# A change to a kernel

A Trainium2 kernel in raw Bass. Each change is traced through the code before it is run; then its result is given, and at the end why.

## The inputs

From the reference program:

~~~python
kernel_name = 'mk_xattn_ffn_d1_seqx_r4_8eb517'
~~~

The reference program's inputs, by name, type and shape:

~~~text
x: float32 [16, 256, 256]
ctx_1024: float32 [16, 256, 256]
L0_xattn_Wq1: float32 [256, 512]
L0_xattn_Wk1: float32 [256, 512]
L0_xattn_Wv1: float32 [256, 512]
L0_xattn_Wk2: float32 [256, 512]
L0_xattn_Wv2: float32 [256, 512]
L0_xattn_Wo: float32 [512, 256]
L0_xattn_bo: float32 [256]
L0_ffn_shared_w1: float32 [512, 256]
L0_ffn_shared_w2: float32 [256, 512]
L0_ffn_expert_w1: float32 [8, 512, 256]
L0_ffn_expert_w2: float32 [8, 256, 512]
L0_ffn_router_w: float32 [8, 256]
L0_ffn_ln_gamma: float32 [256]
L0_ffn_ln_beta: float32 [256]
~~~

## The kernel

This version passes the check below. Parts that the changes do not touch are left out, as marked.

~~~python
from contextlib import ExitStack
import concourse.bass as bass
from concourse import mybir
F32 = mybir.dt.float32
F16 = mybir.dt.float16
F32R = mybir.dt.float32r
I32 = mybir.dt.int32
U32 = mybir.dt.uint32
ALU = mybir.AluOpType
ACT = mybir.ActivationFunctionType
AX = mybir.AxisListType
P = 128
B, T, D = 16, 256, 256
HEADS, DH = 8, 64
INNER = HEADS * DH
KEYS = 2 * T
DC = D // P
IC = INNER // P
# ... lines 19 to 25 stand in the diff
QSCALE = DH ** -0.5
HSCALE = 16.0
RSCALE = 64.0
TILES = B * TB
# ... lines 30 to 38 stand in the diff
TAIL_AT = {0: OT0, 1: WO0, 3: OT1, 4: WO1, 7: HT, 9: ROUTER, 10: UP0, 11: UP1, 14: DOWN}
TAIL = 9
SHARED_Q = 2
PREP = 3
def xattn_ffn(nc, x, ctx_in, wq1, wk1, wv1, wk2, wv2, wo, bo, sw1, sw2, ew1, ew2, router_w, gamma, beta, out):
    rows = nc.dram_tensor("rows", [B * T, 2 * D], F32, kind="Internal").ap()
    with ExitStack() as ctx:
        def sb(name, shape, dt):
            return ctx.enter_context(nc.sbuf_tensor(name, shape, dt))
        def bank(name):
            return ctx.enter_context(nc.psum_tensor(name, [P, 512], F32))
# ... lines 50 to 52 left out
        ident16 = sb("ident16", [P, P], F16)
        ones = sb("ones", [P, P], F32)
# ... lines 55 to 57 left out
        WQ, WK1, WV1, WK2, WV2 = range(5)
        w_hi = sb("w_hi", [P, 5, DC, INNER], F32R)
        w_lo = sb("w_lo", [P, 5, DC, INNER], F32R)
# ... lines 61 to 67 left out
        shared_row = sb("shared_row", [P, D], F32)
        gb = sb("gb", [P, 2, DC], F32)
        bo_row = sb("bo_row", [P, D], F32)
        small = sb("small", [P, D], F32)
        rw_hi = sb("rw_hi", [P, DC, E], F16)
        rw_lo = sb("rw_lo", [P, DC, E], F16)
        x_in = sb("x_in", [P, TB, D], F32)
        c_in = sb("c_in", [P, TB, D], F32)
        x1 = sb("x1", [P, TB, D], F32)
# ... lines 77 to 80 left out
        xt_hi = sb("xt_hi", [P, DC, KEYS], F32R)
        xt_lo = sb("xt_lo", [P, DC, KEYS], F32R)
        q_stage = [sb(f"q_stage{i}", [P, 2, 2, T], F16) for i in range(2)]
# ... lines 84 to 90 stand in the diff
        w_half = sb("w_half", [P, 2, FC], F32)
        above = sb("above", [P, 1024], F16)
        under = sb("under", [P, 1024], F16)
        probs = [sb(f"probs{i}", [P, KEYS], F32) for i in range(2)]
# ... lines 95 to 100 stand in the diff
        ot_lo = sb("ot_lo", [P, IC, P], F32R)
        xb = sb("xb", [P, TB, D], F32)
        x2 = sb("x2", [P, TB, D], F32)
# ... lines 104 to 107 left out
        row = sb("row", [P, TB, 2 * D], F32)
        ht = sb("ht", [P, DC, T], F32)
        ht_hi = sb("ht_hi", [P, DC, T], F16)
        ht_lo = sb("ht_lo", [P, DC, T], F16)
        logits = sb("logits", [P, TILES, E], F32)
        th = sb("th", [P, 2, T], F32)
        gate = [sb(f"gate{i}", [P, 2, T], F32) for i in range(2)]
        g_hi = sb("g_hi", [P, FC, T], F16)
# ... lines 116 to 123 stand in the diff
        small_in = sem("small_in")
        rw_in = sem("rw_in")
        gb_in = sem("gb_in")
# ... lines 127 to 133 left out
        c_loaded = sem("c_loaded")
# ... lines 135 to 140 left out
        f_hi = sem("f_hi")
        f_lo = sem("f_lo")
# ... lines 143 to 149 left out
        sign_ready = sem("sign_ready")
        tern_ready = sem("tern_ready")
        tern_moved = sem("tern_moved")
# ... lines 153 to 159 left out
        inv_ready = sem("inv_ready")
        normed = sem("normed")
# ... lines 162 to 212 left out
        def at_least(eng, s, value):
            if isinstance(value, int) and value <= 0:
                return
            eng.wait_ge(s, value)
        def slots(eng, body):
            for b in range(-1, 2):
                body(b, b % 2, (b + 1) // 2)
            with eng.Fori(1, B // 2 - 1) as i:
                body(i * 2, 0, i)
                body(i * 2 + 1, 1, i + 1)
            for b in range(B - 2, B + 1):
                body(b, b % 2, (b + 1) // 2)
        def is_static(b):
            return isinstance(b, int)
        def has_front(b):
            return not is_static(b) or b + 1 < B
        def has_attention(b):
            return not is_static(b) or 0 <= b < B
        def has_tail(b):
# ... lines 232 to 237 stand in the diff
                mm = nc.tensor.matmul(o, l, r, start=(n == 0), stop=(n == len(terms) - 1))
            return mm
        x_v = x.rearrange("b (t p) d -> b p t d", p=P)
        c_v = ctx_in.rearrange("b (t p) d -> b p t d", p=P)
        rows_v = rows.rearrange("(b t p) d -> b p t d", p=P, t=TB)
        ew1_v = ew1.rearrange("e (c p) d -> e p c d", p=P)
# ... lines 244 to 252 stand in the diff
        landing = [a.rearrange("p a b -> p (a b)").bitcast(F32) for a in landing]
        diag = probs[0][:, 0:2 * P].rearrange("p (c t) -> p c t", c=DC)
        score_e = probs[0][:, 0:TILES * E].rearrange("p (t e) -> p t e", e=E)
        hot = probs[0][:, TILES * E:2 * TILES * E].rearrange("p (t e) -> p t e", e=E)
        exps = probs[1][:, 0:TILES * E].rearrange("p (t e) -> p t e", e=E)
        incl = probs[1][:, TILES * E:2 * TILES * E].rearrange("p (t e) -> p t e", e=E)
# ... lines 259 to 269 left out
        slot_prob = th[:, 0, 96:96 + SLOTS]
# ... lines 271 to 285 left out
        tile_hot = w_raw[:, :].bitcast(F16)[:, 0:TILES * SLOTS].rearrange("p (t a) -> p t a", a=SLOTS)
        map_ids = q_st[1][:, :, :, :].rearrange("p a h t -> p (a h t)")[:, 0:TILES * 2 * SLOTS]\
            .rearrange("p (t g a) -> p t g a", g=2, a=SLOTS)
        map_probs = v_st[0][:, :, :, :, :].rearrange("p a b h t -> p (a b h t)")[:, 0:TILES * 2 * SLOTS]\
            .rearrange("p (t g a) -> p t g a", g=2, a=SLOTS)
        diag_all = k_st[1][:, :, :].rearrange("p a b -> p (a b)").bitcast(F32)
        row_scales = k_st[0][:, :, :].rearrange("p a b -> p (a b)").bitcast(F32)\
            .rearrange("p (e d) -> p e d", e=E)
        g_rows = [row[:, 0, :], row[:, 1, :], probs[0][:, :], probs[1][:, :]]
# ... lines 295 to 297 left out
        e_up = [x1[:, 0:2, :].rearrange("p a b -> p (a b)"), x2[:, 0:2, :].rearrange("p a b -> p (a b)")]
        e_tanh = [xb[:, :, :].rearrange("p a b -> p (a b)"), c_in[:, :, :].rearrange("p a b -> p (a b)")]
        e_gate = [o_sb[:, 0, :], o_sb[:, 1, :]]
# ... lines 301 to 306 stand in the diff
            sp.dma_start(x_in[:, :, :], x_v[0]).then_inc(x_loaded, 16)
            sp.dma_start(c_in[:, :, :], c_v[0]).then_inc(c_loaded, 16)
            for n, w in ((WV2, wv2), (WQ, wq1), (WK1, wk1), (WK2, wk2), (WV1, wv1)):
# ... lines 310 to 318 left out
            sp.wait_ge(tern_ready, 1)
# ... lines 320 to 322 left out
            def body(b, par, e):
                f, t, fp = b + 1, b - 1, 1 - par
                if has_front(b):
                    at_least(sp, tern_ready, f + SHARED_Q)
                    src = (ew1_v if fp == 0 else ew2_v)[bass.ds(e, 1)].rearrange("e p c d -> p (e c) d")
                    sp.dma_start(raw_up if fp == 0 else raw_down, src).then_inc(raw_loaded, 16)
                    if not is_static(b) or f + 1 < B:
                        nb = bass.ds(f + 1, 1)
                        sp.wait_ge(f_full, f * FRONT + SHARED_Q + FC_CTX + 1)
                        sp.dma_start(c_in[:, :, :], c_v[nb].rearrange("b p t d -> p (b t) d")).then_inc(c_loaded, 16)
                        sp.wait_ge(x1_ready, f + 1)
                        sp.dma_start(x_in[:, :, :], x_v[nb].rearrange("b p t d -> p (b t) d")).then_inc(x_loaded, 16)
                    for s in range(2):
                        sp.wait_ge(f_lo, f * SPLIT + Q0 + s + 1)
                        for odd in range(2):
                            for half in range(2):
                                sp.dma_start(q_st[fp][half * DH:(half + 1) * DH, 4 * s + odd:4 * s + odd + 3:2, :, :],
                                             q_stage[s][odd * DH:(odd + 1) * DH, :, :, :]).then_inc(q_stacked[s], 16)
                    for c in range(IC):
                        sp.wait_ge(f_lo, f * SPLIT + K0 + c + 1)
# ... lines 343 to 347 left out
                if has_tail(b):
# ... lines 349 to 353 left out
                    sp.dma_start(rows_v[bass.ds(t, 1)].rearrange("b p t d -> p (b t) d"), row[:, :, :])\
# ... lines 355 to 357 left out
        def _(pool):
            g = nc.gpsimd
            g.memset(ident[:, :], 0.0).then_inc(const_ready, 1)
            g.memset(ident16[:, :], 0.0).then_inc(const_ready, 1)
            g.memset(below16[:, :], 1.0).then_inc(const_ready, 1)
            g.memset(ones[:, :], 1.0).then_inc(const_ready, 1)
            g.memset(ones16[:, :], 1.0).then_inc(const_ready, 1)
            g.memset(minus_half[:, :], -0.5).then_inc(const_ready, 1)
            pool.wait_ge(const_ready, 6)
            for m in (ident, ident16):
                g.affine_select(out=m[:, :], in_=m[:, :], compare_op=ALU.not_equal, fill=1.0, base=0,
# ... lines 369 to 382 stand in the diff
                        pool.wait_ge(prep_free, PREP)
                    g.tensor_tensor(xb[:, :, :], xb[:, :, :], bo_row[:, :].unsqueeze(1).broadcast_to([P, TB, D]),
                                    ALU.add).then_inc(xb_ready, 1)
                    pool.wait_ge(ve2_ready, t + 1)
# ... lines 387 to 392 stand in the diff
                        g.tensor_tensor(gate[j][:, :, :], gate[j][:, :, :], sc, ALU.mult).then_inc(gated, 1)
                        pool.wait_ge(g_hi_ready, t * 2 + j + 1)
                        g.tensor_tensor(g_lo[:, 2 * j:2 * j + 2, :], gate[j][:, :, :], g_hi[:, 2 * j:2 * j + 2, :],
                                        ALU.subtract).then_inc(g_lo_ready, 1)
                    pool.wait_ge(shared_ready, t + 1)
                    g.tensor_tensor(row[:, :, 0:D], row[:, :, 0:D], x2[:, :, :], ALU.add).then_inc(r_ready, 1)
            slots(pool, body)
            pool.wait_ge(rows_stored, 16 * B)
# ... lines 401 to 416 left out
            def gather(a):
                if a >= RING:
                    pool.wait_ge(e_out, a - RING + 1)
                g.indirect_dma_start(out=g_rows[a % RING], out_offset=None, in_=rows,
                                     in_offset=bass.IndirectOffsetOnAxis(ap=slot_idx[:, a:a + 1], axis=0),
                                     bounds_check=B * T - 1, oob_is_err=False).then_inc(gathered[a % RING], 16)
            for a in range(RING):
                gather(a)
            for a in range(SLOTS):
# ... lines 426 to 428 left out
                g.tensor_tensor(e_res[a % 2], e_yv[a % 2], g_rows[a % RING][:, 0:D], ALU.add).then_inc(e_out, 1)
                pool.wait_ge(e_out, a + 1)
                g.indirect_dma_start(out=out, out_offset=bass.IndirectOffsetOnAxis(ap=slot_idx[:, a:a + 1], axis=0),
                                     in_=e_res[a % 2], in_offset=None,
                                     bounds_check=B * T - 1, oob_is_err=False).then_inc(stored[a % 2], 16)
# ... lines 434 to 438 left out
        def _(act):
            a_ = nc.scalar.activation
            for n in range(5):
                act.wait_ge(weights_in, 16 * 6)
# ... lines 443 to 460 stand in the diff
            a_(shared_row[:, :], TBK[:, 0:D], ACT.Copy).then_inc(prep_free, 1)
            act.wait_ge(gb_in, 32)
# ... lines 463 to 486 stand in the diff
                    act.wait_ge(t_full, t * TAIL + j + 1)
                    a_(ot_hi[:, :, :], TBK[:, :].rearrange("p (c t) -> p c t", c=IC), ACT.Copy)\
                        .then_inc(ot_hi_ready, 1)
                elif j == HT:
                    act.wait_ge(t_full, t * TAIL + j + 1)
                    for c in range(DC):
                        last = a_(ht[:, c, :], tb2[:, c, :], ACT.Identity, bias=gb[:, 1, c:c + 1], scale=gb[:, 0, c:c + 1])
                    last.then_inc(ht_ready, 1)
                    act.wait_ge(ht_ready, t + 1)
                    a_(ht_hi[:, :, :], ht[:, :, :], ACT.Copy).then_inc(h_hi_ready, 1)
                elif j == ROUTER:
                    act.wait_ge(t_full, t * TAIL + j + 1)
                    a_(logits[:, bass.ds(t * TB, TB), :], TBK[:, 0:TB * E].rearrange("p (t e) -> p t e", e=E),
                       ACT.Copy).then_inc(logits_ready, 1)
                elif j in (UP0, UP1):
                    act.wait_ge(t_full, t * TAIL + j + 1)
                    for c in range(2):
                        n = 2 * (j - UP0) + c
                        last = a_(th[:, c, :], tb2[:, c, :], ACT.Tanh, scale=half_up[:, n:n + 1])
                    last.then_inc(th_ready, 1)
            def body(b, par, e):
                for u in units_of(b):
                    g = b * UNITS + u
                    if has_front(b) and u - 1 in FRONT_AT:
                        front_hi(b, par, e, FRONT_AT[u - 1])
                    if has_tail(b) and u - 1 in TAIL_AT:
                        tail_act(b, TAIL_AT[u - 1])
                    if (has_attention(b) and not (is_static(b) and b == 0 and u == 0)) or (is_static(b) and b == B and u == 0):
                        act.wait_ge(pt_ready, g)
                        if not (is_static(b) and b == 0 and u < 3):
                            act.wait_ge(pv_done, g - 2)
                        a_(pt_hi[(u + 1) % 2][:, :, :], PT[(u + 1) % 2][:, :].rearrange("p (k i) -> p k i", k=KB),
                           ACT.Copy).then_inc(pt_hi_ready, 1)
                    if has_attention(b):
# ... lines 521 to 534 stand in the diff
                v = S[s][:, 0:DC * P].rearrange("p (c t) -> p c t", c=DC)
                if not (is_static(a) and a < 2):
                    act.wait_ge(e_ht_lo, a - 1)
                for c in range(DC):
                    last = a_(e_htf[s][:, c, :], v[:, c, :], ACT.Identity, bias=gb[:, 1, c:c + 1], scale=gb[:, 0, c:c + 1])
                last.then_inc(e_ht, 1)
                act.wait_ge(e_ht, a + 1)
                if not (is_static(a) and a < 2):
                    act.wait_ge(e_up_full, a - 1)
                a_(e_hth[s], e_htf[s], ACT.Copy).then_inc(e_ht_hi, 1)
            def tanh_and_hi(a, s):
                act.wait_ge(e_u, a + 1)
                a_(e_tanh[s], e_up[s], ACT.Tanh, scale=1.0 / HSCALE).then_inc(e_th, 1)
                act.wait_ge(e_g, a + 1)
                if not (is_static(a) and a < 2):
                    act.wait_ge(e_down_full, a - 1)
                a_(e_gh[s], e_gate[s], ACT.Copy).then_inc(e_g_hi, 1)
# ... lines 552 to 565 left out
        def _(dve):
            v = nc.vector
            for n in range(5):
                dve.wait_ge(w_hi_ready, n + 1)
                v.scalar_tensor_tensor(w_lo[:, n, :, :].rearrange("p c n -> p (c n)"), landing[n],
                                       QSCALE if n == WQ else 1.0,
                                       w_hi[:, n, :, :].rearrange("p c n -> p (c n)").bitcast(F32),
                                       ALU.mult, ALU.subtract).then_inc(w_lo_ready, 1)
            dve.wait_ge(w_hi_ready, 6)
            v.tensor_tensor(wo_lo[:, :, :], landing[5].rearrange("p (c n) -> p c n", c=IC),
                            wo_hi[:, :, :].bitcast(F32), ALU.subtract).then_inc(w_lo_ready, 1)
            def quantise(n, e, down, stage):
                cols, width = (DC, FW) if down else (FC, D)
                raw = raw_down if down else raw_up
                if stage == 0:
                    row_scale(n, e, cols, width, raw, down)
                    return
                if stage == 1:
                    dve.wait_ge(half_ready, n * 3 + 3)
                    at_least(dve, f_full, quant_job(n - 1))
                if stage < 3:
                    side = w_half[:, stage - 1, 0:cols].unsqueeze(2).broadcast_to([P, cols, 1024 // cols])
                    dst = (above, under)[stage - 1][:, :].rearrange("p (c d) -> p c d", c=cols)
                    v.tensor_tensor(dst, raw, side, ALU.is_gt if stage == 1 else ALU.is_lt).then_inc(sign_ready, 1)
                    return
                dve.wait_ge(sign_ready, n * 2 + 2)
                v.tensor_tensor(above[:, :], above[:, :], under[:, :], ALU.subtract).then_inc(tern_ready, 1)
            def row_scale(n, e, cols, width, raw, down):
                dve.wait_ge(raw_loaded, (n + 1) * 16)
                v.tensor_reduce(w_abs[:, 0:cols], raw, AX.X, ALU.add, apply_absolute_value=True).then_inc(abs_ready, 1)
                dve.wait_ge(abs_ready, n + 1)
                v.tensor_scalar(w_abs[:, 0:cols], w_abs[:, 0:cols], 1.0 / width, EPS, ALU.mult, ALU.max)\
                    .then_inc(scale_ready, 1)
                dve.wait_ge(scale_ready, n + 1)
                v.tensor_scalar(w_half[:, 0, 0:cols], w_abs[:, 0:cols], 0.5, None, ALU.mult).then_inc(half_ready, 1)
                v.tensor_scalar(w_half[:, 1, 0:cols], w_abs[:, 0:cols], -0.5, None, ALU.mult).then_inc(half_ready, 1)
                dst = (down_scale if down else up_scale)[:, bass.ds(e, 1), 0:cols].rearrange("p a c -> p (a c)")
                v.tensor_scalar(dst, w_abs[:, 0:cols], 1.0 / HSCALE if down else HSCALE / 2, None, ALU.mult)\
# ... lines 604 to 613 stand in the diff
            v.scalar_tensor_tensor(rw_lo[:, :, :].rearrange("p c e -> p (c e)"), TBK[:, 0:DC * E], RSCALE,
                                   rw_hi[:, :, :].rearrange("p c e -> p (c e)"), ALU.mult, ALU.subtract)\
                .then_inc(prep_free, 1)
            for stage in range(4):
                quantise(1, E, True, stage)
# ... lines 619 to 637 left out
            def normalise_front(b):
                f = b + 1
                dve.wait_ge(rs1_ready, f + 1)
                for i in range(TB):
                    last = v.tensor_scalar(x1[:, i, :], x_in[:, i, :], mv1[:, i, 0:1], rs1[:, i:i + 1],
                                           ALU.subtract, ALU.mult)
# ... lines 644 to 671 stand in the diff
                    .then_inc(normed, 1)
            def tail_dve(b, j):
                t = b - 1
                if j in (OT0, OT1):
                    dve.wait_ge(ot_hi_ready, t * 2 + (j == OT1) + 1)
                    v.tensor_tensor(ot_lo[:, :, :], TBK[:, :].rearrange("p (c t) -> p c t", c=IC),
                                    ot_hi[:, :, :].bitcast(F32), ALU.subtract).then_inc(ot_lo_ready, 1)
                elif j in (WO0, WO1):
                    i = int(j == WO1)
                    dve.wait_ge(t_full, t * TAIL + j + 1)
                    if i == 0:
                        dve.wait_ge(xb_ready, t + 1)
                        at_least(dve, r_ready, t)
                    v.tensor_tensor(x2[:, i, :], TBK[:, 0:D], xb[:, i, :], ALU.add).then_inc(x2_ready, 1)
                elif j in (UP0, UP1):
# ... lines 687 to 719 left out
            def body(b, par, e):
                for u in units_of(b):
                    g = b * UNITS + u
                    if has_attention(b):
                        dve.wait_ge(scores_ready, g + 1)
                        v.tensor_reduce(neg_max[:, u % 4:u % 4 + 1], S[u % 2][:, :], AX.X, ALU.max, negate=True)\
                            .then_inc(max_ready, 1)
                    if has_front(b) and u - 1 in FRONT_AT:
                        front_lo(b, par, FRONT_AT[u - 1])
                    if has_tail(b) and u - 1 in TAIL_AT:
                        tail_dve(b, TAIL_AT[u - 1])
                    if (has_attention(b) and not (is_static(b) and b == 0 and u == 0)) or (is_static(b) and b == B and u == 0):
                        s = (u + 1) % 2
                        dve.wait_ge(pt_hi_ready, g)
                        v.tensor_tensor(pt_lo[s][:, :, :], PT[s][:, :].rearrange("p (k i) -> p k i", k=KB),
                                        pt_hi[s][:, :, :], ALU.subtract).then_inc(pt_lo_ready, 1)
                    if u % 4 == 1 and ((has_attention(b) and not (is_static(b) and b == 0 and u == 1)) or
                                       (is_static(b) and b == B and u == 1)):
                        normalise_heads(b * 4 + u // 4 - 1, (u // 4 - 1) % 4)
                    if has_front(b):
                        if u == 0:
# ... lines 741 to 750 stand in the diff
                        if u == 7:
                            layernorm_tail(b)
# ... lines 753 to 765 left out
            dve.wait_ge(logits_ready, B)
# ... lines 767 to 828 left out
            def split_lo(a, s):
                dve.wait_ge(e_ht_hi, a + 1)
                v.tensor_tensor(e_htl[s], e_htf[s], e_hth[s], ALU.subtract).then_inc(e_ht_lo, 1)
            def gate_up(a, s):
                e = dve.value_load(tile_ei[0:1, bass.ds(a, 1)], min_val=0, max_val=E - 1)
                dve.wait_ge(e_up_full, a + 1)
                sc = up_scale[:, bass.ds(e, 1), :].rearrange("p a c -> p (a c)")
                v.tensor_tensor(e_up[s].rearrange("p (c t) -> p c t", c=FC),
                                PT[s][:, :].rearrange("p (c t) -> p c t", c=FC),
                                spread(sc, [P, FC, P], 2), ALU.mult).then_inc(e_u, 1)
                return e
            def gate_out(a, s):
# ... lines 841 to 843 left out
                v.tensor_tensor(e_gl[s], e_gate[s], e_gh[s], ALU.subtract).then_inc(e_g_lo, 1)
            def scale_out(a, s):
                e = dve.value_load(tile_ei[0:1, bass.ds(a, 1)], min_val=0, max_val=E - 1)
# ... lines 847 to 853 stand in the diff
                split_lo(a, 1)
                gate_up(a - 1, 0)
                gate_out(a - 1, 0)
                if not (is_static(a) and a < 2):
# ... lines 858 to 873 left out
            scale_out(SLOTS - 2, 0)
            scale_out(SLOTS - 1, 1)
# ... lines 876 to 896 stand in the diff
            pe.wait_ge(diag_ready, DC)
            pe.wait_ge(prep_free, 2)
            mm(TBK[:, 0:D], ones[:, :], diag[:, :, :], start=True, stop=True).then_inc(prep_full, 1)
            pe.wait_ge(prep_free, PREP)
# ... lines 901 to 938 stand in the diff
                g = b * UNITS + u
                ib, h = u // HEADS, u % HEADS
# ... lines 941 to 944 left out
                if not (is_static(b) and b == 0 and u < 2):
                    pe.wait_ge(probs_ready, g - 1)
                for k in range(2):
                    last = mm(S[u % 2][:, :], q_st[par][:, h, k, ib * P:(ib + 1) * P], k_st[par][:, h, :],
                              start=(k == 0), stop=(k == 1))
                last.then_inc(scores_ready, 1)
            def transpose_probs(g, s, ring):
                pe.wait_ge(probs_ready, g + 1)
                if ring:
                    pe.wait_ge(pt_lo_ready, g - 1)
                for k in range(KB):
                    last = nc.tensor.transpose(PT[s][:, k * P:(k + 1) * P], probs[s][:, k * P:(k + 1) * P], ident[:, :])
                last.then_inc(pt_ready, 1)
            def weigh_values(g, u, par, group, ring):
                h, k = u % HEADS, u // 4
# ... lines 960 to 966 stand in the diff
                    last = mm(o1, pt_lo[u % 2][:, jb, :], v_st[par][:, 0, jb, h, :], start=False, stop=(jb == KB - 1))
                last.then_inc(pv_done, 1)
            def tail_job(b, j):
# ... lines 970 to 974 left out
                at_least(pe, read, count)
                if j in (OT0, OT1):
                    i = int(j == OT1)
                    pe.wait_ge(normed, t * 4 + 2 * i + 2)
                    for c in range(IC):
                        last = nc.tensor.transpose(TBK[:, c * P:(c + 1) * P], o_sb[:, i, c * P:(c + 1) * P], ident[:, :])
                elif j in (WO0, WO1):
                    last = split_product(TBK[:, 0:D], [(ot_hi[:, c, :], ot_lo[:, c, :], wo_hi[:, c, :], wo_lo[:, c, :])
# ... lines 983 to 989 left out
                elif j == ROUTER:
                    pe.wait_ge(h_lo_ready, t + 1)
                    for i in range(TB):
                        tok = slice(i * P, (i + 1) * P)
                        last = split_product(TBK[:, i * E:(i + 1) * E],
                                             [(ht_hi[:, c, tok], ht_lo[:, c, tok], rw_hi[:, c, :], rw_lo[:, c, :])
                                              for c in range(DC)])
                elif j in (UP0, UP1):
                    for k in range(2):
                        n = 2 * (j - UP0) + k
                        for c in range(DC):
                            w = up16[:, E, c, n * P:(n + 1) * P]
                            mm(tb2[:, k, :], w, ht_hi[:, c, :], start=(c == 0), stop=False)
                            last = mm(tb2[:, k, :], w, ht_lo[:, c, :], start=False, stop=(c == DC - 1))
                else:
                    pe.wait_ge(g_lo_ready, t * 2 + 2)
                    for i in range(TB):
                        tok = slice(i * P, (i + 1) * P)
                        for c in range(FC):
                            mm(tb2[:, i, :], g_hi[:, c, tok], down16[:, E, c, :], start=(c == 0), stop=False)
                            last = mm(tb2[:, i, :], g_lo[:, c, tok], down16[:, E, c, :], start=False, stop=(c == FC - 1))
                last.then_inc(t_full, 1)
            def body(b, par, e):
                last_slot = is_static(b) and b == B
                for u in units_of(b):
                    g = b * UNITS + u
                    if (has_attention(b) and not (is_static(b) and b == 0 and u == 0)) or (last_slot and u == 0):
                        transpose_probs(g - 1, (u + 1) % 2, not (is_static(b) and g - 1 < 2))
                    if (has_attention(b) and not (is_static(b) and b == 0 and u < 2)) or (last_slot and u < 2):
                        pu = (u - 2) % UNITS
                        pp = par if u >= 2 else 1 - par
                        weigh_values(g - 2, pu, pp, b * 4 + (u - 2) // 4, not (is_static(b) and g - 2 < 8))
                    if u + 1 < UNITS and has_attention(b):
                        scores(b, par, u + 1)
                    elif u + 1 == UNITS and (not is_static(b) or b + 1 < B):
                        scores(b + 1, 1 - par, 0)
                    if has_tail(b) and u in TAIL_AT:
                        tail_job(b, TAIL_AT[u])
                    if has_front(b) and u in FRONT_AT:
                        front_job(b, par, FRONT_AT[u])
            slots(pe, body)
            pe.wait_ge(onehot_ready, 1)
            mm(S[0][:, 0:TILES * E], below16[:, :], hot16, start=True, stop=True)
            mm(S[1][:, 0:TILES * E], ones16[:, :], hot16, start=True, stop=True).then_inc(ranks_ready, 1)
# ... lines 1034 to 1040 stand in the diff
                for i in range(TILES):
                    last = mm(TBK[:, n * 2 * SLOTS:(n + 1) * 2 * SLOTS].rearrange("p (g a) -> p g a", g=2),
                              lane_hot[:, i, :], m[:, i, :, :], start=(i == 0), stop=(i == TILES - 1))
            last.then_inc(slots_ready, 1)
            pe.wait_ge(table_ready, 1)
            def rows_to_columns(a, s, k, n):
                pe.wait_ge(gathered[k], (n + 1) * 16)
                if not (is_static(a) and a < 2):
                    pe.wait_ge(e_ht, a - 1)
                for c in range(DC):
                    last = nc.tensor.transpose(S[s][:, c * P:(c + 1) * P], g_rows[k][:, D + c * P:D + (c + 1) * P],
                                               ident[:, :])
                last.then_inc(e_ht_full, 1)
            def up(a, s):
                e = pe.value_load(tile_ei[0:1, bass.ds(a, 1)], min_val=0, max_val=E - 1)
                pe.wait_ge(e_ht_lo, a + 1)
                if not (is_static(a) and a < 2):
                    pe.wait_ge(e_u, a - 1)
                for n in range(FC):
                    for c in range(DC):
                        w = up16[:, bass.ds(e, 1), c, n * P:(n + 1) * P].rearrange("p a f -> p (a f)")
                        o1 = PT[s][:, n * P:(n + 1) * P]
                        mm(o1, w, e_hth[s][:, c, :], start=(c == 0), stop=False)
                        last = mm(o1, w, e_htl[s][:, c, :], start=False, stop=(c == DC - 1))
                last.then_inc(e_up_full, 1)
            def down(a, s):
                e = pe.value_load(tile_ei[0:1, bass.ds(a, 1)], min_val=0, max_val=E - 1)
                pe.wait_ge(e_g_lo, a + 1)
                if not (is_static(a) and a < 2):
# ... lines 1070 to 1077 stand in the diff
                down(a - 2, 0)
                rows_to_columns(a, 0, k, n)
                up(a, 0)
                down(a - 1, 1)
# ... lines 1082 to 1090 left out
            down(SLOTS - 2, 0)
            down(SLOTS - 1, 1)
# ... lines 1093 to 1109 left out
~~~

## The check

Each version is built for the chip and then run in the instruction-level simulator with its race detector on. The run must end, and the outputs must be finite and agree with the reference within bounds. A version can fail by a data race, a semaphore race, a deadlock, NaN or inf, wrong values, a read of memory that it has not written, or a refusal by the build. The simulator fills memory that was never written with NaN and refuses most reads of bytes that still belong to an earlier tile.

## Change 1, to the kernel above

~~~diff
--- before.py
+++ after.py
@@ -19,7 +19,6 @@
 TB = T // P
 KB = KEYS // P
 UNITS = TB * HEADS
-VW = DH + 1
 E, FW = 8, 512
 FC = FW // P
 EPS = 1e-5
@@ -30,9 +29,8 @@
 SLOTS = TILES + E
 RING = 4
 ABSENT = 8192
-FC_CTX, V2, V3, FC_X, Q0, Q1, K0, K1, K2, K3, V0, V1, QUANT = range(13)
-FRONT_AT = {0: FC_CTX, 2: V2, 3: V3, 4: FC_X, 5: Q0, 6: Q1, 7: K0, 8: K1, 9: K2, 10: K3, 11: V0, 12: V1, 14: QUANT}
-QUANTISE_AT = {6: 0, 8: 1, 11: 2, 13: 3}
+FC_CTX, V2, FC_X, V3, Q0, Q1, K0, K1, K2, K3, V0, V1, QUANT = range(13)
+FRONT_AT = {0: FC_CTX, 2: V2, 3: FC_X, 4: V3, 5: Q0, 6: Q1, 7: K0, 8: K1, 9: K2, 10: K3, 11: V0, 12: V1, 14: QUANT}
 FRONT = 13
 SPLIT = 12
 OT0, WO0, OT1, WO1, HT, ROUTER, UP0, UP1, DOWN = range(9)
@@ -84,7 +82,7 @@
         k_stage = [sb(f"k_stage{i}", [P, 2, KEYS], F16) for i in range(2)]
         q_st = [sb(f"q_st{i}", [P, HEADS, 2, T], F16) for i in range(2)]
         k_st = [sb(f"k_st{i}", [P, HEADS, KEYS], F16) for i in range(2)]
-        v_st = [sb(f"v_st{i}", [P, 2, KB, HEADS, VW], F16) for i in range(2)]
+        v_st = [sb(f"v_st{i}", [P, 2, KB, HEADS, DH], F16) for i in range(2)]
         pause = sb("pause", [P, 1], F32)
         w_raw = sb("w_raw", [P, 1024], F32)
         w_abs = sb("w_abs", [P, FC], F32)
@@ -95,6 +93,7 @@
         neg_max = sb("neg_max", [P, 4], F32)
         pt_hi = [sb(f"pt_hi{i}", [P, KB, P], F16) for i in range(2)]
         pt_lo = [sb(f"pt_lo{i}", [P, KB, P], F16) for i in range(2)]
+        sums = sb("sums", [P, UNITS], F32)
         inv_sum = sb("inv_sum", [P, 4], F32)
         o_sb = sb("o_sb", [P, TB, INNER], F32)
         ot_hi = sb("ot_hi", [P, IC, P], F32R)
@@ -116,8 +115,8 @@
         g_lo = sb("g_lo", [P, FC, T], F16)
         S = [bank("S0"), bank("S1")]
         PT = [bank("PT0"), bank("PT1")]
-        O = [bank("O0"), bank("O1")]
-        FB = bank("FB")
+        O = bank("O")
+        FB = [bank("FB0"), bank("FB1")]
         TBK = bank("TBK")
         const_ready = sem("const_ready")
         weights_in = sem("weights_in")
@@ -232,6 +231,10 @@
             return not is_static(b) or b >= 1
         def units_of(b):
             return range(UNITS)
+        def quant_job(n):
+            if is_static(n) and n < SHARED_Q:
+                return n + 1
+            return (n - SHARED_Q) * FRONT + SHARED_Q + QUANT + 1
         def split_product(o, pairs):
             terms = [t for (lh, ll, rh, rl) in pairs for t in ((lh, rh), (lh, rl), (ll, rh))]
             for n, (l, r) in enumerate(terms):
@@ -244,9 +247,9 @@
         ew2_v = ew2.rearrange("e (c p) f -> e p c f", p=P)
         raw_up = w_raw[:, :].rearrange("p (c d) -> p c d", c=FC)
         raw_down = w_raw[:, :].rearrange("p (c f) -> p c f", c=DC)
-        fb2 = FB[:, :].rearrange("p (c t) -> p c t", c=2)
-        fb_heads = FB[:, :].rearrange("p (h d) -> p h d", h=HEADS)
-        fb16 = FB[:, :].bitcast(F16)
+        fb2 = [a[:, :].rearrange("p (c t) -> p c t", c=2) for a in FB]
+        fb_heads = [a[:, :].rearrange("p (h d) -> p h d", h=HEADS) for a in FB]
+        fb16 = [a[:, :].bitcast(F16) for a in FB]
         tb2 = TBK[:, :].rearrange("p (c t) -> p c t", c=2)
         landing = [k_st[0][:, 0:4, :], k_st[0][:, 4:8, :], k_st[1][:, 0:4, :], k_st[1][:, 4:8, :],
                    q_st[1][:, 0:4, :, :].rearrange("p h a t -> p h (a t)"), q_st[1][:, 4:8, :, :].rearrange("p h a t -> p h (a t)")]
@@ -301,6 +304,7 @@
         e_gh = [k_stage[0][:, 0, :], k_stage[0][:, 1, :]]
         e_gl = [k_stage[1][:, 0, :], k_stage[1][:, 1, :]]
         e_yv = [w_raw[:, 0:D], w_raw[:, D:2 * D]]
+        OE = [O[:, 0:D], FB[1][:, 0:D]]
         e_res = [w_raw[:, 2 * D:3 * D], w_raw[:, 3 * D:4 * D]]
         @block.sync
         def _(sp):
@@ -369,14 +373,17 @@
                                 pattern=[[-1, P]], channel_multiplier=1).then_inc(const_ready, 1)
             g.affine_select(out=below16[:, :], in_=below16[:, :], compare_op=ALU.is_gt, fill=0.0, base=0,
                             pattern=[[1, P]], channel_multiplier=-1).then_inc(const_ready, 1)
-            for i in range(2):
-                g.memset(v_st[i][:, 0, :, :, DH:VW], 1.0).then_inc(const_ready, 1)
-                g.memset(v_st[i][:, 1, :, :, DH:VW], 0.0).then_inc(const_ready, 1)
             def body(b, par, e):
-                f, t = b + 1, b - 1
+                f, t, fp = b + 1, b - 1, 1 - par
                 if has_front(b):
                     pool.wait_ge(ve1_ready, f + 1)
                     g.tensor_tensor(rs1[:, :], ve1[:, :], minus_half[:, :], ALU.pow).then_inc(rs1_ready, 1)
+                def ternary():
+                    n = f + SHARED_Q
+                    pool.wait_ge(sign_ready, n * 2 + 2)
+                    g.tensor_tensor(above[:, :], above[:, :], under[:, :], ALU.subtract).then_inc(tern_ready, 1)
+                if has_front(b) and not has_tail(b):
+                    ternary()
                 if has_tail(b):
                     pool.wait_ge(xr_loaded, (t + 1) * 16)
                     if is_static(b) and b == 1:
@@ -387,6 +394,8 @@
                     g.tensor_tensor(rs2[:, :], ve2[:, :], minus_half[:, :], ALU.pow).then_inc(rs2_ready, 1)
                     pool.wait_ge(h_hi_ready, t + 1)
                     g.tensor_tensor(ht_lo[:, :, :], ht[:, :, :], ht_hi[:, :, :], ALU.subtract).then_inc(h_lo_ready, 1)
+                    if has_front(b):
+                        ternary()
                     for j in range(2):
                         pool.wait_ge(gate_ready, t * 2 + j + 1)
                         sc = up_scale[:, E, 2 * j:2 * j + 2].unsqueeze(2).broadcast_to([P, 2, T])
@@ -443,18 +452,18 @@
                 a_(w_hi[:, n, :, :], landing[n].rearrange("p (c n) -> p c n", c=DC), ACT.Copy,
                    scale=QSCALE if n == WQ else 1.0).then_inc(w_hi_ready, 1)
             a_(wo_hi[:, :, :], landing[5].rearrange("p (c n) -> p c n", c=IC), ACT.Copy).then_inc(w_hi_ready, 1)
-            def ternary_move(n, e, down):
+            def ternary_move(n, e, down, k):
                 act.wait_ge(f_full, n[0])
                 if down:
                     dst = down16[:, bass.ds(e, 1), :, :].rearrange("p a c d -> p (a c d)")
                 else:
                     dst = up16[:, bass.ds(e, 1), :, :].rearrange("p a c f -> p (a c f)")
-                a_(dst, fb16, ACT.Copy).then_inc(tern_moved, 1)
-            ternary_move((1,), E, False)
+                a_(dst, fb16[k], ACT.Copy).then_inc(tern_moved, 1)
+            ternary_move((1,), E, False, 1)
             act.wait_ge(prep_full, 1)
             tbr = TBK[:, 0:DC * E].rearrange("p (c e) -> p c e", c=DC)
             a_(rw_hi[:, :, :], tbr, ACT.Copy, scale=RSCALE).then_inc(rw_hi_ready, 1)
-            ternary_move((2,), E, True)
+            ternary_move((2,), E, True, 1)
             act.wait_ge(prep_full, 2)
             a_(bo_row[:, :], TBK[:, 0:D], ACT.Copy).then_inc(prep_free, 1)
             act.wait_ge(prep_full, 3)
@@ -463,24 +472,25 @@
             act.wait_ge(half_up_ready, 1)
             def front_hi(b, par, e, j):
                 f, fp = b + 1, 1 - par
+                k = (j + fp) % 2
                 if j == QUANT:
                     ternary_move((f * FRONT + SHARED_Q + QUANT + 1,),
-                                 e, fp == 1)
+                                 e, fp == 1, k)
                     return
                 act.wait_ge(f_full, f * FRONT + SHARED_Q + j + 1)
                 if j in (FC_CTX, FC_X):
                     lo = T if j == FC_CTX else 0
-                    a_(xt_hi[:, :, lo:lo + T], fb2, ACT.Copy).then_inc(f_hi, 1)
+                    a_(xt_hi[:, :, lo:lo + T], fb2[k], ACT.Copy).then_inc(f_hi, 1)
                 elif j in (V0, V1, V2, V3):
                     jb = {V0: 0, V1: 1, V2: 2, V3: 3}[j]
-                    a_(v_st[fp][:, 0, jb, :, 0:DH], fb_heads, ACT.Copy).then_inc(f_hi, 1)
+                    a_(v_st[fp][:, 0, jb, :, 0:DH], fb_heads[k], ACT.Copy).then_inc(f_hi, 1)
                 elif j in (Q0, Q1):
                     at_least(act, q_stacked[j - Q0], f * 64)
-                    a_(q_stage[j - Q0][:, :, 0, :], fb2, ACT.Copy).then_inc(f_hi, 1)
+                    a_(q_stage[j - Q0][:, :, 0, :], fb2[k], ACT.Copy).then_inc(f_hi, 1)
                 else:
                     c = j - K0
                     at_least(act, k_stacked[c % 2], f * 128 + 64 * (c // 2))
-                    a_(k_stage[c % 2][:, 0, :], FB[:, :], ACT.Copy).then_inc(f_hi, 1)
+                    a_(k_stage[c % 2][:, 0, :], FB[k][:, :], ACT.Copy).then_inc(f_hi, 1)
             def tail_act(b, j):
                 t = b - 1
                 if j in (OT0, OT1):
@@ -521,14 +531,15 @@
                         act.wait_ge(max_ready, g + 1)
                         if not (is_static(b) and b == 0 and u < 2):
                             act.wait_ge(pt_ready, g - 1)
-                        a_(probs[u % 2][:, :], S[u % 2][:, :], ACT.Exp, bias=neg_max[:, u % 4:u % 4 + 1])\
+                        a_(probs[u % 2][:, :], S[u % 2][:, :], ACT.Exp, bias=neg_max[:, u % 4:u % 4 + 1],
+                           accum_out=sums[:, u:u + 1])\
                             .then_inc(probs_ready, 1)
             slots(act, body)
             act.wait_ge(dve_step, 2)
             a_(exps, exps, ACT.Exp, scale=1.0 / RSCALE).then_inc(exps_ready, 1)
             for n in range(4):
                 act.wait_ge(rowscale_full, n + 1)
-                a_(row_scales[:, 2 * n:2 * n + 2, :], FB[:, :].rearrange("p (e d) -> p e d", e=2), ACT.Copy)\
+                a_(row_scales[:, 2 * n:2 * n + 2, :], FB[0][:, :].rearrange("p (e d) -> p e d", e=2), ACT.Copy)\
                     .then_inc(rowscale_free, 1)
             def split_ht(a, s):
                 act.wait_ge(e_ht_full, a + 1)
@@ -604,10 +615,6 @@
                     .then_inc(half_ready, 1)
                 if is_static(n) and n == 0:
                     v.tensor_scalar(half_up[:, :], w_abs[:, :], 0.5, None, ALU.mult).then_inc(half_up_ready, 1)
-            def quant_job(n):
-                if is_static(n) and n < SHARED_Q:
-                    return n + 1
-                return (n - SHARED_Q) * FRONT + SHARED_Q + QUANT + 1
             for stage in range(4):
                 quantise(0, E, False, stage)
             dve.wait_ge(rw_hi_ready, 1)
@@ -644,28 +651,29 @@
                 last.then_inc(x1_ready, 1)
             def front_lo(b, par, j):
                 f, fp = b + 1, 1 - par
+                k = (j + fp) % 2
                 if j == QUANT:
                     return
                 n = j
                 dve.wait_ge(f_hi, f * SPLIT + n + 1)
                 if j in (FC_CTX, FC_X):
                     lo = T if j == FC_CTX else 0
-                    v.tensor_tensor(xt_lo[:, :, lo:lo + T], fb2, xt_hi[:, :, lo:lo + T].bitcast(F32), ALU.subtract)\
+                    v.tensor_tensor(xt_lo[:, :, lo:lo + T], fb2[k], xt_hi[:, :, lo:lo + T].bitcast(F32), ALU.subtract)\
                         .then_inc(f_lo, 1)
                 elif j in (V0, V1, V2, V3):
                     jb = {V0: 0, V1: 1, V2: 2, V3: 3}[j]
-                    v.tensor_tensor(v_st[fp][:, 1, jb, :, 0:DH], fb_heads, v_st[fp][:, 0, jb, :, 0:DH], ALU.subtract)\
+                    v.tensor_tensor(v_st[fp][:, 1, jb, :, 0:DH], fb_heads[k], v_st[fp][:, 0, jb, :, 0:DH], ALU.subtract)\
                         .then_inc(f_lo, 1)
                 elif j in (Q0, Q1):
                     s = j - Q0
-                    v.tensor_tensor(q_stage[s][:, :, 1, :], fb2, q_stage[s][:, :, 0, :], ALU.subtract).then_inc(f_lo, 1)
+                    v.tensor_tensor(q_stage[s][:, :, 1, :], fb2[k], q_stage[s][:, :, 0, :], ALU.subtract).then_inc(f_lo, 1)
                 else:
                     s = (j - K0) % 2
-                    v.tensor_tensor(k_stage[s][:, 1, :], FB[:, :], k_stage[s][:, 0, :], ALU.subtract).then_inc(f_lo, 1)
+                    v.tensor_tensor(k_stage[s][:, 1, :], FB[k][:, :], k_stage[s][:, 0, :], ALU.subtract).then_inc(f_lo, 1)
             def normalise_heads(n, k):
-                o4 = O[k % 2][:, 0:4 * VW].rearrange("p (h d) -> p h d", h=4)
+                o4 = O[:, (k % 2) * 4 * DH:(k % 2 + 1) * 4 * DH].rearrange("p (h d) -> p h d", h=4)
                 dve.wait_ge(pv_done, (n + 1) * 4)
-                v.reciprocal(inv_sum[:, :], o4[:, :, DH]).then_inc(inv_ready, 1)
+                v.reciprocal(inv_sum[:, :], sums[:, 4 * k:4 * k + 4]).then_inc(inv_ready, 1)
                 dve.wait_ge(inv_ready, n + 1)
                 dst = o_sb[:, k // 2, (k % 2) * 4 * DH:(k % 2 + 1) * 4 * DH].rearrange("p (h d) -> p h d", h=4)
                 v.tensor_tensor(dst, o4[:, :, 0:DH], inv_sum[:, :].unsqueeze(2).broadcast_to([P, 4, DH]), ALU.mult)\
@@ -741,10 +749,10 @@
                             stats_front(b)
                         if u == 1:
                             variance_front(b)
-                        if u == 3:
+                        if u == 2:
                             normalise_front(b)
-                        if u in QUANTISE_AT:
-                            quantise(b + 1 + SHARED_Q, e, par == 0, QUANTISE_AT[u])
+                        if u in (4, 6, 8):
+                            quantise(b + 1 + SHARED_Q, e, par == 0, u // 2 - 2)
                     if has_tail(b):
                         if u - 1 in TAIL_AT:
                             residual_stats(b, TAIL_AT[u - 1])
@@ -847,7 +855,7 @@
                 dve.wait_ge(e_down_full, a + 1)
                 if not (is_static(a) and a < 2):
                     dve.wait_ge(e_out, a - 1)
-                v.scalar_tensor_tensor(e_yv[s], O[s][:, 0:D], slot_prob[:, bass.ds(a, 1)],
+                v.scalar_tensor_tensor(e_yv[s], OE[s], slot_prob[:, bass.ds(a, 1)],
                                        row_scales[:, bass.ds(e, 1), :].rearrange("p a d -> p (a d)"),
                                        ALU.mult, ALU.mult).then_inc(e_y, 1)
             def round_(a):
@@ -876,21 +884,21 @@
         @block.tensor
         def _(pe):
             mm = nc.tensor.matmul
-            pe.wait_ge(const_ready, 13)
-            def transpose_ternary(n, down):
+            pe.wait_ge(const_ready, 9)
+            def transpose_ternary(n, down, k):
                 pe.wait_ge(tern_ready, n + 1)
                 for i in range(8):
                     outer, inner = (i // DC, i % DC) if down else (i // FC, i % FC)
                     cols, width = (inner * FW + outer * P, FW) if down else (inner * D + outer * P, D)
-                    last = nc.tensor.transpose(fb16[:, i * P:(i + 1) * P], above[:, cols:cols + P], ident16[:, :])
+                    last = nc.tensor.transpose(fb16[k][:, i * P:(i + 1) * P], above[:, cols:cols + P], ident16[:, :])
                 last.then_inc(f_full, 1)
-            transpose_ternary(0, False)
+            transpose_ternary(0, False, 1)
             pe.wait_ge(rw_in, 16)
             for c in range(DC):
                 last = nc.tensor.transpose(TBK[:, c * E:(c + 1) * E], small[0:E, c * P:(c + 1) * P], ident[0:E, 0:E])
             last.then_inc(prep_full, 1)
             pe.wait_ge(tern_moved, 1)
-            transpose_ternary(1, True)
+            transpose_ternary(1, True, 1)
             pe.wait_ge(small_in, 16)
             pe.wait_ge(prep_free, 1)
             mm(TBK[:, 0:D], ones[0:1, :], small[0:1, :], start=True, stop=True).then_inc(prep_full, 1)
@@ -901,38 +909,43 @@
             pe.wait_ge(w_lo_ready, 6)
             def front_job(b, par, j):
                 f, fp = b + 1, 1 - par
+                k = (j + fp) % 2
                 if j == FC_CTX:
+                    at_least(pe, f_lo, f * SPLIT)
+                    pe.wait_ge(c_loaded, (f + 1) * 16)
+                elif j in (V2, Q0):
+                    pe.wait_ge(f_lo, f * SPLIT + j)
+                else:
+                    pe.wait_ge(f_lo, f * SPLIT + j - 1)
+                if j == V2:
                     pe.wait_ge(tern_moved, f + SHARED_Q)
-                    pe.wait_ge(c_loaded, (f + 1) * 16)
-                else:
-                    pe.wait_ge(f_lo, f * SPLIT + j)
                 if j in (FC_CTX, FC_X):
                     if j == FC_X:
                         pe.wait_ge(x1_ready, f + 1)
                     src = c_in if j == FC_CTX else x1
                     for i in range(TB):
                         for c in range(DC):
-                            last = nc.tensor.transpose(fb2[:, c, i * P:(i + 1) * P], src[:, i, c * P:(c + 1) * P],
+                            last = nc.tensor.transpose(fb2[k][:, c, i * P:(i + 1) * P], src[:, i, c * P:(c + 1) * P],
                                                        ident[:, :])
                 elif j in (V0, V1, V2, V3):
                     jb = {V0: 0, V1: 1, V2: 2, V3: 3}[j]
                     w = WV1 if jb < TB else WV2
                     cols = slice(jb * P, (jb + 1) * P)
-                    last = split_product(FB[:, :], [(xt_hi[:, c, cols], xt_lo[:, c, cols], w_hi[:, w, c, :], w_lo[:, w, c, :])
+                    last = split_product(FB[k][:, :], [(xt_hi[:, c, cols], xt_lo[:, c, cols], w_hi[:, w, c, :], w_lo[:, w, c, :])
                                                     for c in range(DC)])
                 elif j in (Q0, Q1):
-                    for k in range(2):
-                        cols = slice((2 * (j - Q0) + k) * P, (2 * (j - Q0) + k + 1) * P)
-                        last = split_product(fb2[:, k, :], [(w_hi[:, WQ, c, cols], w_lo[:, WQ, c, cols],
+                    for n in range(2):
+                        cols = slice((2 * (j - Q0) + n) * P, (2 * (j - Q0) + n + 1) * P)
+                        last = split_product(fb2[k][:, n, :], [(w_hi[:, WQ, c, cols], w_lo[:, WQ, c, cols],
                                                              xt_hi[:, c, 0:T], xt_lo[:, c, 0:T]) for c in range(DC)])
                 elif j == QUANT:
-                    transpose_ternary(f + SHARED_Q, fp == 1)
+                    transpose_ternary(f + SHARED_Q, fp == 1, k)
                     return
                 else:
                     cols = slice((j - K0) * P, (j - K0 + 1) * P)
-                    for k, w in enumerate((WK1, WK2)):
-                        last = split_product(fb2[:, k, :], [(w_hi[:, w, c, cols], w_lo[:, w, c, cols],
-                                                             xt_hi[:, c, k * T:(k + 1) * T], xt_lo[:, c, k * T:(k + 1) * T])
+                    for n, w in enumerate((WK1, WK2)):
+                        last = split_product(fb2[k][:, n, :], [(w_hi[:, w, c, cols], w_lo[:, w, c, cols],
+                                                                xt_hi[:, c, n * T:(n + 1) * T], xt_lo[:, c, n * T:(n + 1) * T])
                                                             for c in range(DC)])
                 last.then_inc(f_full, 1)
             def scores(b, par, u):
@@ -960,7 +973,7 @@
                 if u % 4 == 0 and ring:
                     pe.wait_ge(normed, group - 1)
                 pe.wait_ge(pt_lo_ready, g + 1)
-                o1 = O[k % 2][:, (u % 4) * VW:(u % 4 + 1) * VW]
+                o1 = O[:, h * DH:(h + 1) * DH]
                 for jb in range(KB):
                     mm(o1, pt_hi[u % 2][:, jb, :], v_st[par][:, 0, jb, h, :], start=(jb == 0), stop=False)
                     mm(o1, pt_hi[u % 2][:, jb, :], v_st[par][:, 1, jb, h, :], start=False, stop=False)
@@ -1034,7 +1047,7 @@
             pe.wait_ge(dmat_ready, 1)
             for n in range(4):
                 at_least(pe, rowscale_free, n)
-                mm(FB[:, :], ones[:, :], diag_all[:, n * 512:(n + 1) * 512], start=True, stop=True)\
+                mm(FB[0][:, :], ones[:, :], diag_all[:, n * 512:(n + 1) * 512], start=True, stop=True)\
                     .then_inc(rowscale_full, 1)
             pe.wait_ge(maps_ready, 4)
             for n, m in enumerate((map_ids, map_probs)):
@@ -1070,8 +1083,8 @@
                     pe.wait_ge(e_y, a - 1)
                 for c in range(FC):
                     w = down16[:, bass.ds(e, 1), c, :].rearrange("p a d -> p (a d)")
-                    mm(O[s][:, 0:D], e_gh[s][:, c * P:(c + 1) * P], w, start=(c == 0), stop=False)
-                    last = mm(O[s][:, 0:D], e_gl[s][:, c * P:(c + 1) * P], w, start=False, stop=(c == FC - 1))
+                    mm(OE[s], e_gh[s][:, c * P:(c + 1) * P], w, start=(c == 0), stop=False)
+                    last = mm(OE[s], e_gl[s][:, c * P:(c + 1) * P], w, start=False, stop=(c == FC - 1))
                 last.then_inc(e_down_full, 1)
             def round_(a, k, n):
                 up(a - 1, 1)
~~~

### Trace

1. Hunks in order.
 - Constants: VW goes; front order becomes FC_CTX, V2, FC_X, V3; QUANTISE_AT goes.
 - `v_st` narrows to DH; `sums` [P,16] F32 is new.
 - PSUM: `O` becomes one bank, `FB` two; `OE` = O and FB[1].
 - `quant_job` moves to the shared helpers; the fb views become lists.
 - Pool: four memsets go, `ternary()` is added.
 - ACT: bank index `k`; Exp gains `accum_out=sums[:, u:u+1]`; row scales use FB[0].
 - DVE: `normalise_heads` reads `sums` and half of `O`; `normalise_front` moves to u=2; quantise stages 0 to 2 run at u=4, 6, 8.
 - PE: const_ready 9, new front waits, `o1 = O[:, h * DH:(h + 1) * DH]`, OE in `down`.

2. Constant count. Six memsets, two affine_selects in the loop and one for below16 give 9. `pe.wait_ge(const_ready, 9)` matches, and no ones column is needed any more. Closed.

3. PSUM space: S 2, PT 2, O 1, FB 2, TBK 1 make 8 banks of 2 KiB. It fits. SBUF growth is 64 bytes for `sums`, against a narrower `v_st`.

4. Is an FB bank rewritten before its readers finish? k=(j+fp)%2.
 - Start: both shared transposes use bank 1, the second after tern_moved 1. At b=-1, fp=0: FC_CTX takes bank 0 and V2 takes bank 1, after `tern_moved, f + SHARED_Q` = 2.
 - Within a front, job j waits f_lo >= 12f+j-1, so jobs 0 to j-2 are drained, including the earlier user of that bank. V2 and Q0 wait through j-1, as their operands need: V2 needs xt of the context, Q0 needs xt of x.
 - Across fronts: QUANT uses bank fp, and the next V2 uses (1+1-fp)%2 = fp. Its tern_moved wait covers that. V1 uses (11+fp)%2 = 1-fp, the next FC_CTX's bank, covered by f_lo >= 12f.
 - V3 (j=3) reads context columns already split before V2. K and V0/V1 come after FC_X. Closed.

5. Does the Pool ternary race with anything? `tern_ready` now has DVE for n=0,1 and Pool from n=2. Pool's n=2 waits sign_ready 6, which follows DVE's n=2 comparison, which waits f_full >= quant_job(1)=2; PE gave that after tern_ready 2. The increments are ordered.
 - Before n's stage 1 overwrites `above`, DVE waits quant_job(n-1). For n=3, f=1: n-1=2 gives 0+2+12+1=15, the QUANT count of front 0. That also proves Pool has read `under`.
 - SP refills w_raw only after tern_ready f+2, past both comparisons. All operands are SBUF F16, legal for GpSimd.

6. Can that ternary deadlock? In body b with a tail, Pool waits h_hi_ready (HT issued at PE u=7, ACT u=8), then signs made at DVE u=8, then gates from UP0 at u=10. PE needs tern_ready at u=14. ve1_ready comes from DVE u=1, and normalise_front follows at u=2; x1_ready is needed by PE at u=3. The previous Pool body depends only on body b-1's DOWN. No cycle is visible. For b=-1 and b=0 the call occurs without a tail; b=B-1 and b=B have no front.

7. Is `sums` written before it is read, and kept long enough? ACT writes column u with the Exp. Group n waits pv_done 4(n+1), which follows PE's probs_ready waits for those heads. Reuse comes 16 units later, for example column 12 in the next batch after max_ready from DVE u=12, while the read ended by inv_ready at DVE u=1. Closed.

8. Bounds and views: `map_probs` takes 32*2*40=2560 of v_st's 2*4*8*64=4096 elements. `o1` reaches 8*64=512 columns, one bank exactly. Each head ends its jb loop before the next head's start flag, so clearing the bank's written bits harms no open group.

9. Does the one O bank separate PE's writes from DVE's reads? DVE reads columns 0-255 or 256-511 in
 `v.tensor_tensor(dst, o4[:, :, 0:DH], inv_sum...)`.
 PE's guard is `if u % 4 == 0 and ring: pe.wait_ge(normed, group - 1)`, left as it was. With two banks, group n+1 and group n lay apart and that guard only protected group n-1.
 First trip, b=0: at DVE u=5, pt_lo for head 4 is issued first, raising pt_lo_ready to 5. Then `normalise_heads(0, 0)` waits pv_done 4 and reads O columns 0-255.
 PE at u=6 runs `weigh_values(4, ...)`, with ring false because 4<8. Its wait is pt_lo_ready >= 5, already met before the normalisation. It writes O columns 256-319, same bank, all 128 partitions.

10. Does some other PE wait order these two? Before that write PE passes probs_ready 6 (ACT, following max_ready 6 at the top of DVE u=5), pt_lo_ready 4 in `transpose_probs(5)` if ring, and Q0's f_lo at u=5, given by V3's front_lo earlier in DVE u=5. Q1 comes after the weigh at u=6. Each increment precedes normalise_heads in DVE's stream, so none proves it complete. PE could therefore write while DVE reads.

11. Middle trip, group 8: `normed >= 7` shows groups 0 to 6 done; group 7 may still be read from O's upper half while group 8 writes the lower half. Last trip, group 63: the wait is 62, leaving group 62 free to overlap. The bytes are disjoint, but the Trainium skill's PSUM page says a TensorE write and a VectorE read on one bank and quadrant collide even at disjoint columns, so the column split does not separate them.

12. Expert phase: FB[0] row scales and OE follow the loops through DVE and PE waits; OE[0] and OE[1] are separate banks. No earlier fault appears there.

13. Weighing: the FB rotation, the Pool ternary and `sums` close by their waits. The unguarded sharing of bank O recurs on nearly every group from the first batch. The forecast is a PSUM bank conflict between `weigh_values` and `normalise_heads`; the remaining doubt is whether the two meet closely enough, or at bank rather than byte grain, to be reported.

Verdict before the run: it fails with a data race (chance of passing: 30 in 100).

### Result

The version failed with a data race.

~~~text
PsumBankConflict: PSUM bank conflict (core 0): DVE READ(O) and the earlier PE WRITE(O) both use PSUM bank 4, partitions 0-31, and nothing orders them: the earlier instruction is PE instruction #257 and engine DVE is only synchronized with PE instructions through #232.
Prior Instruction I-4291 :  PE Matmult out=[dt.float32@O_set+256:[[512, 128], [1, 64]]] in=[dt.float16@v_st0_set+1280:[[4096, 128], [1, 64]], dt.float16@pt_hi0_set+256:[[512, 128], [1, 128]]] start_tensor_calc=False stop_tensor_calc=False tile_size=(128, 128) tile_position=(0, 0) 
Current Instruction I-2372 : DVE TensorTensor wait:S[inv_ready]>=1 out=[dt.float32@o_sb_set:[[1024, 128], [1, 256]]] in=[dt.float32@O_set:[[512, 128], [1, 256]], dt.float32@inv_sum_set:[[4, 128], [1, 4], [0, 64]]] op=AluOpType.mult  update:S[normed]++1
~~~

## Trying a fix

Step 9 found it. PE #257 writes `O_set+256`, head 4's columns, while DVE, synchronized only through PE #232, reads columns 0-255 in bank 4. Every group's first write must wait for `normed` to reach `group`, group 1 included; this one guard also cures step 11's cases.

~~~diff
--- before.py
+++ after.py
@@ -971,6 +971,6 @@
             def weigh_values(g, u, par, group, ring):
                 h, k = u % HEADS, u // 4
-                if u % 4 == 0 and ring:
-                    pe.wait_ge(normed, group - 1)
+                if u % 4 == 0:
+                    at_least(pe, normed, group)
                 pe.wait_ge(pt_lo_ready, g + 1)
                 o1 = O[:, h * DH:(h + 1) * DH]
~~~

Count `group` means every earlier group has been read before PE writes `O` again; group 0 needs no wait. The new risk is a deadlock. PE stops at u = 2, 6, 10 or 14, while `normalise_heads` runs at DVE u one lower and needs only `pv_done` and jobs PE issued by then, so no cycle appears. A fault in left-out lines or a value error that the race hid remains possible. Chance of passing: 84 in 100.

The patched version passed the check.

The run confirms that waiting for `normed` to reach `group` orders these accesses and brings no deadlock in the simulator; the patched version was not run on a chip. It cures the fault and gives up PE's overlap with the previous group's normalisation at each group's start. The forecast's "needs only `pv_done` and jobs PE issued by then" is false as worded: `normalise_heads` also waits for DVE's own `inv_ready`, and the DVE stream before it waits for ACT, for example through `pt_hi_ready`.

## Why change 1 failed

The deciding rule is bank by quadrant, from the Trainium skill's PSUM page: disjoint columns still collide, and colliding reads mostly return wrong data, so a chip would be harmed when the accesses overlap (this kernel was not run there). Before the change `O[k % 2]` put consecutive groups in different banks, so a guard on the group two back, with the exemption `g - 2 < 8`, was enough.

The trace in hindsight. The forecast was right. Steps 9 and 10 decided it: the first finds the two accesses in one bank, the second rules out the other printed waits.

Two statements are false. Step 4 says Q0 waits through j-1 as its operands need, but they need FC_X, which is j-2 and which the ordinary wait already covers; the wait is only stricter than needed. The other is in step 6: "depends only on body b-1's DOWN". That Pool body also waits on `ve1_ready`, `ve2_ready`, `xr_loaded`, `sign_ready`, `h_hi_ready`, `gate_ready` and `g_hi_ready`.

The result settles step 13's doubt: the check works by bank, not byte, and needs only missing order. Step 12 rested partly on left-out lines, as did step 10 for `scores`. The pass of the patched version shows no further fault in the FB rotation, the Pool ternary or `sums`, which it keeps.

To carry over. When two PSUM banks used in alternation are merged into one, recount the writer's wait and its first-trip exemption against readers of the whole bank, since disjoint columns do not separate a TensorE write from a VectorE read.
